# A change to a kernel

A Trainium2 kernel in raw Bass. Each change is traced through the code before it is run; then its result is given, and at the end why.

## The inputs

From the reference program:

~~~python
kernel_name = 'mk_recurrent_d2_jaxref_r4_91b905'
~~~

The reference program's inputs, by name, type and shape:

~~~text
L0_attn_x: float32 [4, 2048, 256]
L0_attn_w_qkv: float32 [768, 256]
L0_attn_w_out: float32 [256, 256]
L0_attn_b_out: float32 [256]
L0_ffn_gate_w: float32 [16, 256]
L0_ffn_We1: float32 [16, 127, 256]
L0_ffn_be1: float32 [16, 127]
L0_ffn_We3: float32 [16, 127, 256]
L0_ffn_be3: float32 [16, 127]
L0_ffn_We2: float32 [16, 255, 128]
L0_ffn_be2: float32 [16, 255]
L0_ffn_Ws1: float32 [255, 256]
L0_ffn_bs1: float32 [255]
L0_ffn_Ws3: float32 [255, 256]
L0_ffn_bs3: float32 [255]
L0_ffn_Ws2: float32 [255, 256]
L0_ffn_bs2: float32 [255]
L1_attn_W_q: float32 [256, 256]
L1_attn_W_k: float32 [256, 256]
L1_attn_W_v: float32 [256, 256]
L1_attn_W_o: float32 [256, 256]
L1_attn_gn_weight: float32 [256]
L1_attn_gn_bias: float32 [256]
L1_ffn_w_gate: float32 [704, 256]
L1_ffn_w_up: float32 [704, 256]
L1_ffn_w_down: float32 [256, 704]
~~~

## The kernel

This version passes the check below. Parts that the changes do not touch are left out, as marked.

~~~python
from contextlib import ExitStack
import math
import numpy as np
import concourse.bass as bass
from concourse import mybir
ALU = mybir.AluOpType
ACT = mybir.ActivationFunctionType
AX = mybir.AxisListType.X
F32, F16, BF16, I32 = mybir.dt.float32, mybir.dt.float16, mybir.dt.bfloat16, mybir.dt.int32
P = 128
D = 256
C = D // P
BATCH, SEQ = 4, 2048
TOK = BATCH * SEQ
TILES = TOK // P
TB = SEQ // P
G = 4
GROUPS = TILES // G
H, DH = 16, 16
E, TOPK = 16, 2
# ... lines 21 to 27 left out
FF = 704
FFC = -(-FF // P)
BLK = 16
SUB = 64
# ... lines 32 to 34 left out
Y_SCALE, ST_SCALE = 2.0 ** -4, 2.0 ** -8
WS = 64.0
# ... lines 37 to 42 left out
PAIR_STEPS = -(-(SLOT_TILES // EXPERT_TILES + EXPERT_LAG) // WORDS) * WORDS
PACK = {}
# ... lines 45 to 49 left out
PACKQ = {"q": (0, D), "out": (D, D)}
# ... lines 51 to 53 left out
BIAS = {"e": (0, E * EB), "s13": (E * EB, 2 * SINTER), "s2": (E * EB + 2 * SINTER, OUTW),
# ... lines 55 to 65 left out
LATE = GUW + (2 * FF // P + FFC) * D
class Tile:
    def __init__(self, n, slot, pair, slot4=None):
        self.n, self.slot, self.pair, self.slot4 = n, slot, pair, slot4
# ... lines 70 to 81 left out
def pipeline(eng, count, stages, slots=LAG, head=None):
    depth = max(skew for skew, _ in stages)
    start = depth + (slots if head is None else head) + (count - depth) % slots
    def step(i, c):
        for skew, stage in stages:
            k = c - skew
            if i is None and 0 <= k < count:
                stage(Tile(k, k % LAG, k // LAG, k % slots))
            elif i is not None:
                stage(Tile(slots * i + k, k % LAG, slots // LAG * i + k // LAG, k % slots))
    for s in range(min(start, count)):
        step(None, s)
    if count > start:
        with eng.Fori(0, (count - start) // slots) as i:
            for r in range(slots):
                step(i, start + r)
    for s in range(count, count + depth):
        step(None, s)
# ... lines 100 to 112 left out
class Phase(ExitStack):
# ... lines 114 to 121 left out
    def sb(self, name, shape, dt=F32):
        return self.enter_context(self.nc.sbuf_tensor(f"{self.name}_{name}", shape, dt))
    def sem(self, name):
        self.used.append(self.nc.alloc_semaphore(name=f"{self.name}_{name}"))
        return self.used[-1]
    def sems(self, names):
        return [self.sem(n) for n in names.split()]
    def slot_sems(self, name):
        return [self.sem(f"{name}{u}") for u in range(LAG)]
# ... lines 131 to 133 left out
def through(eng, passed):
    eng.sem_inc(passed, 1)
# ... lines 136 to 141 left out
class SplitWeights:
    def __init__(self, ph, loads, jobs, stages=None):
        self.loads, self.jobs = loads, jobs
        self.stages = stages or [ph.sb(f"stage{n}", list(src.shape)) for n, (src, _, _) in enumerate(jobs)]
        self.landed_at = [ph.sem(f"stage{n}") for n in range(len(jobs))]
        self.const, self.hi, self.lo = ph.sems("wconst whi wlo")
    def sp_load(self, sp):
        for stage, ready, (src, _, _) in zip(self.stages, self.landed_at, self.jobs):
            sp.dma_start(stage[:], src).then_inc(ready, 16)
        for dst, src in self.loads:
            sp.dma_start(dst, src).then_inc(self.const, 16)
# ... lines 153 to 170 left out
class Quant:
    MAGIC = 2.0 ** 22
    LEAST = 1.5 * 2.0 ** 22
    def __init__(self, ph, name, width, scale, work=None, rstep=None):
        self.width, self.blocks, self.scale_out = width, width // BLK, scale
        sb = lambda n, w, dt=F32: ph.sb(f"{name}_{n}", [P, LAG, w], dt)
# ... lines 177 to 186 left out
        (self.am, self.st, self.rs, self.v, self.mg, self.up, self.q, self.xq, self.hi, self.lo, self.filled) = (
            ph.sem(f"{name}_{n}") for n in "amax step rstep v magic up q xq hi lo filled".split())
# ... lines 189 to 244 left out
        act.activation(out, self.shaped(t, out), ACT.Copy, scale=self.scale_out).then_inc(self.hi, 1)
# ... lines 246 to 289 left out
class WeightRounding:
# ... lines 291 to 294 left out
    def __init__(self, ph, ps, w_dram, ident, GU, DN):
        self.w_dram, self.ident = w_dram, ident
# ... lines 297 to 301 left out
        self.s_win = [ph.sem(f"win{n}") for n in range(self.STEPS)]
        self.s_turn, self.s_evac = ph.sems("wturn wevac")
        self.bank = ps[:, 7, :].bitcast(F16)
        self.groups = []
        for part in range(2):
# ... lines 307 to 312 left out
        for at, src, cs in ((0, self.dn_hi, range(0, 4)), (4, self.dn_hi, range(4, 8)), (8, self.dn_hi, range(8, both)),
                            (both, self.dn_lo, range(0, 3)), (both + 3, self.dn_lo, range(3, FFC))):
            self.groups.append((DN[:, at:at + len(cs), :],
                                [src[:, t, c * P:(c + 1) * P] for c in cs for t in range(self.DN_TILES)]))
# ... lines 317 to 354 left out
    def pe_turn(self, pe, n):
# ... lines 356 to 358 left out
        for k, tile in enumerate(self.groups[n][1]):
            ins = pe.transpose(self.bank[:, k * P:(k + 1) * P], tile, self.ident[:])
        ins.then_inc(self.s_turn, 1)
    def act_evacuate(self, act, n):
        dst, tiles = self.groups[n]
        act.wait_ge(self.s_turn, n + 1)
        src = self.bank[:, 0:len(tiles) * P]
        if n >= self.gu_groups:
            src = src.rearrange("p (c m) -> p c m", m=D)
        act.activation(dst, src, ACT.Copy).then_inc(self.s_evac, 1)
def phase_norm_ffn(nc, ps, x_dram, mhalf, xT_all, xq_T, GU, DN, W1, apart, loads, jobs):
    half, both, K, U = FF // 2, 2 * FF // P, 11, 2
    PAIRS = TILES // U
    with Phase(nc, "ffn") as ph:
# ... lines 373 to 389 left out
        at = [FF + u * 64 for u in range(2 * LAG)]
        fq = QuantApart(ph, "fq", FF, 1.0, work=[spare[:, 0:FF]],
                        rstep=[spare[:, at[u]:at[u] + FF // BLK] for u in range(LAG)])
        nq = QuantLeast(ph, "nq", U * D, 1.0, work=[ps[:, 7, :]],
                   rstep=[spare[:, at[LAG + u]:at[LAG + u] + U * D // BLK] for u in range(LAG)])
        least = spare[:, at[-1] + 64:at[-1] + 128]
        fq.least = nq.least = least
        stage = nq.val[:].rearrange("p u k -> p (u k)")
        s_xin, s_turn, s_qturn, s_hT = (ph.slot_sems(n) for n in ("xin", "turn", "qturn", "hT"))
        s_sum, s_sq, s_ve, s_rstd, s_shift, s_xn, s_hi, s_lo, s_pass = ph.sems(
            "sum sq ve rstd shift xn hi lo pass")
        s_up, s_th, s_h = ([ph.sem(f"{n}{k}") for k in range(2)] for n in ("up", "th", "h"))
        s_upc, s_down, s_g, s_const, s_whi, s_wlo, s_least, s_away = ph.sems("upc down g const whi wlo least away")
        s_stage = [ph.sem(f"stage{n}") for n in range(len(jobs))]
# ... lines 404 to 406 left out
        def _(sp):
# ... lines 408 to 411 left out
            def turn_x(p):
                sp.wait_ge(s_lo, done(p))
                sp.dma_start_transpose(xT_all[:, U * p.n:U * p.n + U].rearrange("p k c m -> p (k c) m"),
                                       flat(x16[:, p.slot])).then_inc(s_turn[p.slot], 16)
            def turn_q(p):
# ... lines 417 to 419 left out
                if p.n == PAIRS - 1:
                    for u in range(LAG):
                        sp.wait_ge(s_turn[u], 16 * (PAIRS // LAG))
                        sp.wait_ge(s_qturn[u], 16 * (PAIRS // LAG))
                    for dst, src in loads:
                        sp.dma_start(dst, src).then_inc(s_const, 16)
# ... lines 426 to 435 left out
        def _(pe):
            prime(pe, *s_up, s_down)
            def project(k):
# ... lines 439 to 461 left out
            pipeline(pe, TILES, [(8, down), (0, project(0)), (0, project(1))], 4)
        @block.scalar
        def _(act):
# ... lines 465 to 490 left out
            def upper(p):
                act.wait_ge(s_xn, done(p))
                act.wait_ge(s_turn[p.slot], slot_free(p))
# ... lines 494 to 513 left out
            def weights_hi(t):
                for n, job in enumerate(jobs):
                    if isinstance(t.n, int) and t.n == TILES - 6 + 5 * n:
                        act.wait_ge(s_stage[n], 16)
                        act.activation(job[1], stage, ACT.Copy, scale=WS).then_inc(s_whi, 1)
            pipeline(act, TILES, [(K, sigmoid(0)), (K, up_copy), (6, even(lambda p: nq.act_magic(act, p))),
# ... lines 520 to 523 left out
        def _(dve):
# ... lines 525 to 542 left out
            def weights_lo(t):
                for n, job in enumerate(jobs):
                    if isinstance(t.n, int) and t.n == TILES - 6 + 5 * n:
                        dve.wait_ge(s_whi, n + 1)
                        dve.scalar_tensor_tensor(job[2], stage, WS, job[1], ALU.mult, ALU.subtract).then_inc(s_wlo, 1)
            pipeline(dve, TILES, [(K + 1, swish),
# ... lines 549 to 563 left out
        def _(pool):
# ... lines 565 to 567 left out
            def mean(p):
                pool.wait_ge(s_sum, done(p))
                pool.wait_ge(s_sq, free(p))
                through(pool, s_pass)
                pool.tensor_scalar(away[:, p.slot], sums[:, p.slot], -1 / D, None, ALU.mult).then_inc(s_away, 1)
            def rsqrt(p):
                pool.wait_ge(s_sq, done(p))
                through(pool, s_pass)
# ... lines 576 to 594 left out
            pipeline(pool, TILES, [(K + 4, lambda t: fq.pool_value(pool, t)),
# ... lines 596 to 601 left out
def phase_front(nc, ps, x_dram, ident, mhalf, mhalf8, xT_all, x16_dram, gate, scores, loads, jobs, consts, w_lo, w_hi,
                pos_lo, pos_hi, tile_expert, slots_dram, zeros, spare, b16, b_dram, B16, B_out, s_zeroed):
    fewer, rev, tile_start, padding, ones, spread = consts
    EARLY = 3 * TILES // 4
    with Phase(nc, "front") as ph:
# ... lines 607 to 628 left out
        s_xin, s_store = ([ph.sem(f"{n}{u}") for u in range(4)] for n in ("xin", "store"))
        (s_fill, s_stats, s_mv, s_ve, s_rstd, s_shift, s_xn, s_hi, s_lo, s_tr, s_eva, s_evd, s_gate, s_m, s_z, s_exp,
         s_sum, s_rsum, s_sc) = ph.sems("fill stats mv ve rstd shift xn hi lo tr eva evd gate m z exp sum rsum sc")
        (s_step, s_hit, s_cnt, s_last, s_choice, s_share, s_beyond, s_zero, s_bout, s_bin, s_digits,
         s_word) = ph.sems("step hit cnt last choice share beyond zero bout bin digits word")
# ... lines 634 to 642 left out
        def _(sp):
# ... lines 644 to 660 left out
            sp.wait_ge(s_zero, 1)
# ... lines 662 to 664 left out
            sp.wait_ge(s_zero, 3)
# ... lines 666 to 674 left out
        def _(pool):
            for dst, value in ((mhalf[:, 0:G], -0.5), (mhalf8[:], -0.5), (mhalf[:, G:2 * G], 0.5)):
                pool.memset(dst, value).then_inc(s_fill, 1)
            pool.wait_ge(s_fill, 3)
            pool.memset(zeros, 0.0).then_inc(s_zero, 1)
# ... lines 680 to 692 left out
            pool.memset(B16[:], 0.0).then_inc(s_zero, 1)
            pool.memset(B_out[:], 0.0).then_inc(s_zero, 1)
# ... lines 695 to 738 left out
        def _(pe):
            weights.wait_constants(pe)
            def turn(t):
                pe.wait_ge(s_lo, t.n + 1)
                if t.n >= 3:
                    pe.wait_ge(s_eva, t.n - 2)
                    pe.wait_ge(s_evd, t.n - 2)
                for k in range(G):
                    for c in range(2 * C):
                        at = (k % 2 * 2 * C + c) * P
                        ins = pe.transpose(trans[t.n % 3][k // 2][:, at:at + P], x16[:, t.n % 4, k, c * P:(c + 1) * P],
                                           ident[:])
                ins.then_inc(s_tr, 1)
# ... lines 752 to 764 left out
            unrolled(GROUPS, [(3, route), (2, turn)])
# ... lines 766 to 774 left out
            pe.matmul(words, digits[:, 0:1], spread[:], start=True, stop=True).then_inc(s_word, 1)
        @block.vector
        def _(dve):
# ... lines 778 to 810 left out
            def softmax(t):
# ... lines 812 to 817 left out
                dve.tensor_tensor(scores[:, :, t.n * G:(t.n + 1) * G].rearrange("p e k -> p k e"), pexp[:, u],
                                  rsum[:, u].unsqueeze(2).to_broadcast([P, G, E]), ALU.mult).then_inc(s_sc, 1)
            over_e = lambda v, s: v[:, s].unsqueeze(1).to_broadcast([P, E, s.stop - s.start])
            def folded(op, src, part, out, s):
                step(dve.tensor_tensor(part[:, 0:E // 2, s], src[:, 0:E // 2, s], src[:, E // 2:E, s], op))
# ... lines 823 to 825 left out
            def largest_of(src, best, s):
                folded(ALU.max, src, cand, best, s)
                step(dve.tensor_tensor(eq16[:, :, s], src[:, :, s], over_e(best, s), ALU.is_ge))
# ... lines 829 to 834 left out
            def between(t):
                if t.n == EARLY // G - 1:
# ... lines 837 to 840 left out
                    largest_of(scores, m1, early)
# ... lines 842 to 851 left out
            largest_of(scores, m1, later)
            ordered(c1, later)
            one_hot(c1, hot16, later)
            step(dve.scalar_tensor_tensor(rest, hot16, -4.0, scores[:], ALU.mult, ALU.add))
# ... lines 856 to 893 left out
def phase_dense(nc, ps, xT_all, w0, bias, ones2, half, kv_sum, pos_lo, pos_hi, x16_dram, slots_dram, z_dram, e_dram, E16, late, s_zeroed):
    s13, s2 = 2 * SINTER, OUTW
    ZLAG = 6
    with Phase(nc, "dense") as ph:
# ... lines 898 to 902 left out
        rows = late[:, LAG * 2 * D * 2 + 4 * 2 * D:LAG * 2 * D * 2 + 4 * 2 * D + 4 * 2 * D * 2].bitcast(F32).rearrange(
# ... lines 904 to 908 left out
        x16 = late[:, LAG * 2 * D * 2:LAG * 2 * D * 2 + 4 * 2 * D].rearrange("p (u k) -> p u k", u=4)
        junk = late[:, 0:LAG * 2 * D * 2].bitcast(F32).rearrange("p (u k d) -> p u k d", u=LAG, k=2)
# ... lines 911 to 913 left out
        (s_kv, s_sh, s_ke, s_kr, s_vhi, s_th, s_vlo, s_kp, s_u, s_s, s_khi, s_sq, s_klo, s_time, s_hhi, s_hlo,
         s_kvs, s_kvadd, s_z, s_zc, s_zsq, s_fill, s_pass, s_te, s_zfill, s_kmax) = ph.sems(
            "kv sh ke kr vhi th vlo kp u s khi sq klo time hhi hlo kvs kvadd z zc zsq fill pass te zfill kmax")
        s_hT, s_x16, s_scat = ([ph.sem(f"{n}{u}") for u in range(4)] for n in ("hT", "x16", "scat"))
        s_store = [ph.sem(f"store{u}") for u in range(4)]
        e_stage = ph.sb("e_stage", [P, 4, EQ])
        s_ehi, s_elo = ph.sems("ehi elo")
        s_eload = [ph.sem(f"eload{u}") for u in range(4)]
# ... lines 922 to 929 left out
        def _(sp):
# ... lines 931 to 934 left out
            def turn(t):
                sp.wait_ge(s_hlo, done(t))
                if t.n >= 4:
                    sp.wait_ge(s_z, t.n - 4 + LAG + 1)
                sp.dma_start_transpose(hT[:, t.n % 4], hs16[:, t.n % 4].rearrange("p k d -> p (k d)")
                                       ).then_inc(s_hT[t.n % 4], 16)
# ... lines 941 to 944 left out
            def expert_load(t):
                if t.n >= 4:
                    sp.wait_ge(s_elo, t.n - 3)
                at = quarter(t.n % 4)
                sp.dma_start(e_stage[:, t.n % 4, 0:at.stop - at.start], e_dram[t.n // 4][:, at]).then_inc(s_eload[t.n % 4], 16)
            unrolled(TILES, [(7, turn), (0, rows_in), (11, expert_load), (12, store)])
# ... lines 951 to 953 left out
        def _(pe):
            prime(pe, s_kv, s_sh, s_kvs, s_z)
            pe.wait_ge(s_fill, 2)
# ... lines 957 to 959 left out
            def project(t):
                pe.wait_ge(s_kmax, free(t))
                for c in range(C):
                    ins = split3(pe, kvp[t.slot], xk(t, c), (w0("kv", c, 0), w0("kv", c, 1)), c == 0, c == C - 1)
                ins.then_inc(s_kv, 1)
                pe.wait_ge(s_s, free(t))
# ... lines 966 to 969 left out
            def kv_product(t):
                pe.wait_ge(s_klo, done(t))
                pe.wait_ge(s_vlo, done(t))
# ... lines 973 to 991 left out
            unrolled(TILES, [(7, down), (3, kv_product), (0, project)], 4)
        @block.scalar
        def _(act):
            prime(act, s_vhi, s_ke, s_kr, s_th, s_khi, s_sq, s_hhi, s_zc, s_zsq)
            act.wait_ge(s_zfill, 1)
            def nonlinear(t):
                u = t.slot
                act.wait_ge(s_kv, done(t))
                act.wait_ge(s_kvs, free(t))
                act.activation(v16[:, u, 0, :, 0:P], kvp[u][:, D:2 * D].rearrange("p (c m) -> p c m", c=C),
                               ACT.Copy, scale=1 / WS).then_inc(s_vhi, 1)
# ... lines 1003 to 1005 left out
                act.wait_ge(s_u, free(t))
# ... lines 1007 to 1009 left out
            def key_hi(t):
# ... lines 1011 to 1013 left out
                act.wait_ge(s_s, done(t))
# ... lines 1015 to 1030 left out
            def expert_hi(t):
                at = quarter(t.slot4)
                act.wait_ge(s_eload[t.slot4], 16 * (t.n // 4) + 16)
                part = E16[:, bass.ds(t.n // 4, 1), 0, at].rearrange("p o k -> p (o k)")
                act.activation(part, e_stage[:, t.slot4, 0:at.stop - at.start], ACT.Copy, scale=WS).then_inc(s_ehi, 1)
            pipeline(act, TILES, [(8, z_out), (3, hidden_hi), (2, key_hi), (1, nonlinear), (10, expert_hi)], 4)
        @block.vector
        def _(dve):
            prime(dve, s_vlo, s_kmax, s_kp, s_u, s_s, s_klo, s_hlo)
            dve.memset(v16[:, :, 0, :, P:P + 2], 1.0).then_inc(s_fill, 1)
            dve.memset(v16[:, :, 1, :, P:P + 2], 0.0).then_inc(s_fill, 1)
            dve.wait_ge(s_fill, 2)
            def elementwise(t):
                u = t.slot
                dve.wait_ge(s_kr, done(t))
                dve.scalar_tensor_tensor(v16[:, u, 1, :, 0:P], kvp[u][:, D:2 * D].rearrange("p (c m) -> p c m", c=C),
                                         1 / WS, v16[:, u, 0, :, 0:P], ALU.mult, ALU.subtract).then_inc(s_vlo, 1)
                dve.scalar_tensor_tensor(kmax[:, u], kvp[u][:, 0:D], 1 / WS, kr[:, u], ALU.mult, ALU.add).then_inc(s_kmax, 1)
                dve.wait_ge(s_th, done(t))
                dve.scalar_tensor_tensor(u1[:, u], th[:, u], 1.0, shp[u][:, 0:SINTER], ALU.add, ALU.mult).then_inc(s_u, 1)
                dve.wait_ge(s_u, done(t))
                if not isinstance(t.n, int) or t.n >= 4:
                    dve.wait_ge(s_hhi, t.n - 4 + LAG + 1)
                dve.scalar_tensor_tensor(hs[t.slot4][:, 1:D], u1[:, u], 0.5 / WS / WS, shp[u][:, SINTER:s13],
                                         ALU.mult, ALU.mult).then_inc(s_s, 1)
# ... lines 1056 to 1069 left out
            def expert_lo(t):
                at = quarter(t.n % 4)
                dve.wait_ge(s_ehi, t.n + 1)
                hi, lo = (E16[:, t.n // 4, k, at] for k in range(2))
                dve.scalar_tensor_tensor(lo, e_stage[:, t.n % 4, 0:at.stop - at.start], WS, hi, ALU.mult,
# ... lines 1075 to 1077 left out
        def _(pool):
# ... lines 1079 to 1081 left out
            def times(n):
# ... lines 1083 to 1091 left out
                through(pool, s_pass)
# ... lines 1093 to 1096 left out
            def scatter(t):
                pool.wait_ge(s_x16[t.n % 4], 16 * (t.n // 4) + 16)
                through(pool, s_pass)
# ... lines 1100 to 1110 left out
def phase_experts(nc, ps, E16, B16, ones2, power, tile_expert, slots_dram, rows_dram, late, kv_sum, kvm16, blocks, heads):
    up, width, U = 2 * INTER, INTER + 1, EXPERT_TILES
    count = SLOT_TILES // U
    OLAG = 5
    with Phase(nc, "experts") as ph:
        gT = ph.sb("gT", [P, 3, 2 * C, 2 * U, P], F16)
        th, u1 = ph.sb("th", [P, LAG, U, INTER]), ph.sb("u1", [P, LAG, U, INTER])
        rows = late[:, 0:4 * 2 * U * D * 2].bitcast(F32).rearrange("p (u j k d) -> p u j k d", u=4, j=2, k=U)
# ... lines 1119 to 1125 left out
        masked = late[:, 0:BATCH * C * KVW * 2].bitcast(F32).rearrange("p (b c k) -> p b c k", b=BATCH, c=C)
        (s_up, s_th, s_u, s_s, s_sq, s_te, s_time, s_hhi, s_hlo, s_down, s_oc, s_osq, s_teo, s_one, s_pass,
         s_step) = ph.sems("up th u s sq te time hhi hlo down oc osq teo one pass step")
        s_gT = [ph.sem(f"gT{u}") for u in range(3)]
        s_store, s_hT = ([ph.sem(f"{n}{u}") for u in range(4)] for n in ("store", "hT"))
# ... lines 1131 to 1157 left out
        def _(pool):
            prime(pool, s_time)
            pool.wait_ge(s_one, 1)
            def times(n):
# ... lines 1162 to 1169 left out
                through(pool, s_pass)
# ... lines 1171 to 1175 left out
        def _(pe):
# ... lines 1177 to 1180 left out
            def experts(n, j):
# ... lines 1182 to 1184 left out
                held["project"] = [v // E ** k % E for k in range(U)]
# ... lines 1186 to 1188 left out
            def experts_first(t):
                if isinstance(t.n, int) and t.n < EXPERT_LAG:
                    experts(t.n, t.n % WORDS)
            def project(t):
                pe.wait_ge(s_gT[t.slot4 // 2 % 3], 16 * (t.n // 6) + 16)
                pe.wait_ge(s_s, free(t))
                for k in range(U):
                    e = held["project"][k]
                    w = lambda part, at, n: E16[:, bass.ds(e, 1), part, at:at + n].rearrange("p o n -> p (o n)")
# ... lines 1198 to 1213 left out
            pipeline(pe, count, [(EXPERT_LAG, experts_both), (0, experts_first), (EXPERT_LAG, down), (0, project)], 12)
        @block.scalar
        def _(act):
            prime(act, s_th, s_hhi, s_oc, s_osq)
            def gate(t):
                act.wait_ge(s_up, done(t))
                act.wait_ge(s_u, free(t))
# ... lines 1221 to 1235 left out
            pipeline(act, count, [(7, output), (3, hidden_hi), (1, gate)], 4)
        @block.vector
        def _(dve):
            prime(dve, s_u, s_s, s_sq, s_hlo, s_te, s_teo)
# ... lines 1240 to 1250 left out
            def square(t):
                dve.wait_ge(s_s, done(t))
# ... lines 1253 to 1267 left out
            def hidden(t):
                u = t.slot
                dve.wait_ge(s_th, done(t))
                dve.scalar_tensor_tensor(u1[:, u], th[:, u], 1.0, hp[u][:, :, 0:INTER], ALU.add, ALU.mult).then_inc(s_u, 1)
                dve.wait_ge(s_u, done(t))
                if not isinstance(t.n, int) or t.n >= 4:
                    dve.wait_ge(s_hhi, t.n - 4 + LAG + 1)
                dve.scalar_tensor_tensor(hs[t.slot4][:, :, 1:width], u1[:, u], 0.5 / WS / WS, hp[u][:, :, INTER:up],
                                         ALU.mult, ALU.mult).then_inc(s_s, 1)
# ... lines 1277 to 1279 left out
            pipeline(dve, count, [(7, out_clamp),
# ... lines 1281 to 1284 left out
def phase_attend_combine(nc, ps, xT_all, wq, B_out, ones2, ident, kvm16, x_dram, w_fp4, GU, DN, z_dram, rows_dram,
                         w_lo, w_hi, pos_lo, pos_hi, x1_dram):
    U, ROWS, SECOND, OUTS = 2, 6, 2, 3
    N, count = U * P, TILES // U
    with Phase(nc, "both") as ph:
# ... lines 1290 to 1296 left out
        s_q, s_qn, s_qe, s_qp, s_qhi, s_qlo, s_num, s_den, s_rden, s_o, s_ohi, s_olo, s_out, s_log = ph.sems(
            "q qn qe qp qhi qlo num den rden o ohi olo out log")
# ... lines 1299 to 1310 left out
        s_ga, s_store = ([ph.sem(f"{n}{u}") for u in range(ROWS)] for n in ("ga", "store"))
        s_gb = [ph.sem(f"gb{u}") for u in range(SECOND)]
        s_ss = [None] + [ph.sem(f"ss{k}") for k in (1, 2)]
        s_fill, s_grow, s_growth, s_first, s_sqr, s_diff, s_max, s_norm = ph.sems("fill grow growth first sqr diff max norm")
        s_weight, s_ob, s_y1, s_y2, s_y3, s_gate, s_sg, s_x1 = ph.sems("weight ob y1 y2 y3 gate sg x1")
        weights = WeightRounding(ph, ps, w_fp4, ident, GU, DN)
# ... lines 1317 to 1339 left out
        def _(sp):
# ... lines 1341 to 1348 left out
            def turn(t):
                sp.wait_ge(s_ohi, done(t))
                sp.wait_ge(s_olo, done(t))
                sp.wait_ge(s_out, free(t))
                sp.dma_start_transpose(oT[:, t.slot].rearrange("p k c m -> p (k c) m"),
                                       o16[:, t.slot].rearrange("p k a d -> p (k a d)")).then_inc(s_oT[t.slot], 16)
# ... lines 1355 to 1359 left out
            for i in rounds:
                attend(2 * i, [(7, turn)])
                if group(i - 1):
                    load_z(group(i - 1))
                attend(2 * i + 1, [(7, turn)])
# ... lines 1365 to 1373 left out
        def _(pe):
            prime(pe, s_q, s_num, s_out)
            def queries(t):
# ... lines 1377 to 1384 left out
                ins.then_inc(s_q, 1)
            def numerators(t):
                pe.wait_ge(s_qlo, done(t))
                pe.wait_ge(s_qhi, done(t))
                pe.wait_ge(s_o, prev(t))
                for k in range(U):
                    for c in range(C):
                        kv = [kvm16[:, t.n // (TB // U), part, c] for part in range(2)]
                        for n, (a, b) in enumerate(((0, 0), (1, 0), (0, 1))):
                            ins = pe.matmul(nps[:, k, c], q16[:, t.slot, a, c, k * P:(k + 1) * P], kv[b],
# ... lines 1395 to 1407 left out
            stages = [(8, output), (4, numerators), (0, queries)]
# ... lines 1409 to 1414 left out
        def _(pool):
            prime(pool, s_olo)
            pool.memset(power[:], -0.5).then_inc(s_fill, 1)
            pool.wait_ge(s_fill, 1)
# ... lines 1419 to 1421 left out
            def gather(t, pos, dst, slot, arrived, tiles=range(G)):
                for k in tiles:
                    at = bass.IndirectOffsetOnAxis(ap=pos[:, t.n * G + k:t.n * G + k + 1], axis=0)
                    pool.indirect_dma_start(dst[:, slot, k], None, rows_dram, at).then_inc(arrived[slot], 16)
# ... lines 1426 to 1454 left out
        def _(act):
            prime(act, s_qn, s_qe, s_qhi, s_ohi)
            weights.fq.prime_act(act)
            act.wait_ge(s_log, 1)
            def negative(t):
                act.wait_ge(s_q, done(t))
# ... lines 1461 to 1464 left out
            def query_hi(t):
                act.wait_ge(s_qp, done(t))
                act.wait_ge(s_num, free(t))
                act.activation(q16[:, t.slot, 0], qp[:, t.slot], ACT.Copy, scale=1 / WS).then_inc(s_qhi, 1)
# ... lines 1469 to 1522 left out
        def _(dve):
            prime(dve, s_qp, s_qlo, s_den, s_rden, s_o)
            dve.memset(log_ws[:], float(np.log(WS))).then_inc(s_log, 1)
            def query(t):
                u = t.slot
                dve.wait_ge(s_qe, done(t))
                dve.wait_ge(s_qhi, free(t))
                dve.wait_ge(s_qlo, free(t))
                dve.scalar_tensor_tensor(qp[:, u], qps[u], 0.0, qe[:, u], ALU.max, ALU.add).then_inc(s_qp, 1)
            def query_lo(t):
                u = t.slot
                dve.wait_ge(s_qhi, done(t))
                dve.wait_ge(s_num, free(t))
                dve.scalar_tensor_tensor(q16[:, u, 1], qp[:, u], 1 / WS, q16[:, u, 0], ALU.mult, ALU.subtract).then_inc(s_qlo, 1)
# ... lines 1537 to 1608 left out
                dve.tensor_scalar(diff[:, u, which], diff[:, u, which], EPS_T, None, ALU.max).then_inc(s_max, 1)
            stages = [(2, query), (5, divide), (3, query_lo)]
            weights.dve_begin(dve)
            for i in rounds:
                if group(i - 2):
                    second(group(i - 2), i)
                if group(i - 3):
                    third(group(i - 3), i)
                attend(2 * i, stages)
                if group(i - 4):
                    result(group(i - 4), 0)
                if group(i - 1):
                    first(group(i - 1), i)
                if group(i - 2) or group(i - 3):
                    inner(i)
                attend(2 * i + 1, stages)
                if group(i - 4):
                    result(group(i - 4), 1)
                    add_input(group(i - 4))
                if i in low_at:
                    weights.dve_low(dve, low_at[i])
                if i in rounded_at:
                    weights.dve_round(dve, rounded_at[i])
                if i in scaled_at:
                    weights.dve_scale(dve, scaled_at[i])
WRAP = 8
def after(t):
    return t.n + (WRAP + 1)
def ago(t, back):
    return t.n + (WRAP + 1 - back)
def prime_wrap(eng, *sems):
    for s in sems:
        eng.sem_inc(s, WRAP)
def phase_retention(nc, ps, xT_all, w1, tables, ident, ystat, yT_all, late):
    parity, causal, kdecay, qdecay, sdecay, keep_state = tables
    DIAG, U = 2 * D + DH, 3
    with Phase(nc, "ret") as ph:
        vpad = ph.sb("vpad", [P, U, 2 * DIAG], F16)
        v16 = ph.sb("v16", [P, U, SUBS, 2, D], F16)
        kd = ph.sb("kd", [P, U, D])
        kd16 = ph.sb("kd16", [P, U, 2, D], F16)
# ... lines 1650 to 1671 stand in the diff
            at = e * DIAG + part * D
            return vpad[:, u, at:at + D].rearrange("p (g x m) -> p g x m", x=2, m=DH)[:, :, 0]
        def all_heads(rows, u, part, lo):
            both = vpad[rows, u].rearrange("p (e k) -> p e k", e=2)
            return both[:, :, part * D + lo:part * D + lo + DH]
        @block.sync
        def _(sp):
            def spread(t):
                sp.wait_ge(s_y, ago(t, 3))
                through(sp, s_spass)
                sp.wait_ge(s_vlo, after(t))
                sp.wait_ge(s_vhi, after(t))
                for s in range(SUBS):
                    for e in range(2):
# ... lines 1686 to 1695 stand in the diff
                pe.wait_ge(s_qlo, after(t))
                pe.wait_ge(s_t1, after(t))
                if not isinstance(t.n, int) or t.n + 1 < TILES:
                    pe.wait_ge(s_qd, ago(t, -1))
                pe.wait_ge(s_p, ago(t, 1))
                for c in range(C):
                    for s in range(SUBS):
                        for n, (a, b) in enumerate(passes):
                            for r in range(4):
                                rows = slice(32 * r, 32 * r + 32)
                                col = (s * C + c) * SUB
                                ins = pe.matmul(sps[:, r, col:col + SUB],
                                                kx16[rows, t.slot4, a, c, s].rearrange("p e j -> p (e j)"),
                                                q16[rows, t.slot4, b, c, s * SUB:(s + 1) * SUB],
# ... lines 1710 to 1725 stand in the diff
                pe.wait_ge(s_p, ago(t, 1))
                pe.wait_ge(s_t1, ago(t, 1))
                through(pe, s_pass)
                for c in range(C):
                    for n, (a, b) in enumerate(passes):
                        for r in range(4):
                            for s in range(SUBS):
                                rows = slice(s * SUB, (s + 1) * SUB)
                                at = c * P + 32 * r
                                out = ups[32 * r:32 * r + 32, s, c * 2 * DH:(c + 1) * 2 * DH]
                                ins = pe.matmul(out.rearrange("p (e m) -> p e m", e=2), kd16[rows, t.slot4, a, at:at + 32],
                                                all_heads(rows, t.slot4, b, at),
                                                start=c == 0 and n == 0, stop=n == 2, skip_group_check=True)
                ins.then_inc(s_u, 1)
            def results(t):
                pe.wait_ge(s_sthi, after(t))
                pe.wait_ge(s_stlo, after(t))
                pe.wait_ge(s_phi, after(t))
# ... lines 1744 to 1751 stand in the diff
                            for r in range(4):
                                rows = slice(32 * r, 32 * r + 32)
                                col = (s * C + c) * SUB
                                pe.matmul(yps[rows, c, s * SUB:(s + 1) * SUB],
                                          v16[:, t.slot4, s, a, c * P + 32 * r:c * P + 32 * r + 32],
                                          p16[:, t.slot4, b, r, col:col + SUB],
                                          start=c == 0 and s == 0 and n == 0, stop=False, skip_group_check=True)
                for c in range(C):
                    for s in range(SUBS):
                        for n, (a, b) in enumerate(passes):
                            for r in range(4):
                                rows = slice(32 * r, 32 * r + 32)
                                ins = pe.matmul(yps[rows, c, s * SUB:(s + 1) * SUB],
                                                st16[rows, t.slot4, a, s, c * 2 * DH:(c + 1) * 2 * DH],
                                                q16[rows, t.slot4, b, c, s * SUB:(s + 1) * SUB],
                                                start=False, stop=n == 2, skip_group_check=True)
                ins.then_inc(s_y, 1)
            def project(t):
                x = xT_all[:, bass.ds(t.n, 1)].rearrange("p o c m -> p (o c) m")
                pe.wait_ge(s_vlo, ago(t, 3))
                pe.wait_ge(s_kd, ago(t, 3))
                for c in range(C):
                    ins = split3(pe, ps[:, 4 + t.slot4, :], (x[:, c], x[:, C + c]), (w1("kv", c, 0), w1("kv", c, 1)),
                                 c == 0, c == C - 1)
                ins.then_inc(s_kv, 1)
            def queries(t):
                x = xT_all[:, bass.ds(t.n, 1)].rearrange("p o c m -> p (o c) m")
                pe.wait_ge(s_qd, ago(t, 1))
                if not isinstance(t.n, int) or t.n >= 2:
                    pe.wait_ge(s_p, ago(t, 2))
                for j in range(C):
                    for c in range(C):
                        w = [w1("q", c, part, j * P, P) for part in range(2)]
                        for n, (a, b) in enumerate(passes):
# ... lines 1786 to 1792 stand in the diff
            act.wait_ge(s_zero, 2)
            def keep_result(t):
                act.wait_ge(s_y, after(t))
                act.activation(yT_all[:, bass.ds(t.n, 1)].rearrange("p o c m -> p (o c) m"), yps, ACT.Copy,
                               scale=1 / Y_SCALE).then_inc(s_yev, 1)
            def values(t):
                u = t.slot4
                act.wait_ge(s_kv, after(t))
                act.wait_ge(s_u, ago(t, 3))
                if not isinstance(t.n, int) or t.n >= U:
                    act.wait_ge(s_vx[u], 64 * (t.n // U))
                both = vps[t.slot4].rearrange("p (g e m) -> p g e m", e=2, m=DH)
                for e in range(2):
# ... lines 1806 to 1814 stand in the diff
                ins.then_inc(s_kx, 1)
# ... lines 1816 to 1822 stand in the diff
                act.wait_ge(s_y, ago(t, 3))
                act.activation(q16[:, t.slot4, 0], qd[:, t.slot4], ACT.Copy).then_inc(s_qhi, 1)
            def scores_hi(t):
                act.wait_ge(s_p, after(t))
                act.wait_ge(s_y, ago(t, 3))
                act.activation(p16[:, t.slot4, 0], pm[:, t.slot4], ACT.Copy).then_inc(s_phi, 1)
            def states_hi(t):
                u = t.slot4
                act.wait_ge(s_r1, after(t))
                act.wait_ge(s_r0, ago(t, 1))
                act.wait_ge(s_y, ago(t, 3))
                act.activation(st16[:, u, 0], state[:, u], ACT.Copy).then_inc(s_sthi, 1)
            pipeline(act, TILES, [(6, keep_result), (4, states_hi), (2, keys_hi), (1, values), (3, keys_T),
                                  (3, queries_hi), (4, scores_hi)], 3)
        @block.vector
        def _(dve):
            prime_wrap(dve, s_vlo, s_kd, s_qd, s_t0, s_r1, s_t1, s_r0, s_p, s_stat)
            dve.memset(vpad[:], 0.0).then_inc(s_zero, 1)
            dve.memset(state[:, 0, 0], 0.0).then_inc(s_zero, 1)
            dve.wait_ge(s_zero, 2)
            def masked(t):
                dve.wait_ge(s_s, after(t))
                dve.wait_ge(s_phi, ago(t, 3))
                dve.wait_ge(s_plo, ago(t, 3))
                dve.tensor_tensor(pm[:, t.slot4], sps, causal[:].unsqueeze(1).to_broadcast([P, 4, RC]),
                                  ALU.mult).then_inc(s_p, 1)
            def keys(t):
                dve.wait_ge(s_vhi, after(t))
                dve.wait_ge(s_kdhi, ago(t, 3))
                dve.wait_ge(s_kdlo, ago(t, 3))
                dve.tensor_tensor(kd[:, t.slot4], kt[t.slot4], kdecay[:], ALU.mult).then_inc(s_kd, 1)
            def values(t):
                u = t.slot4
                both = vps[t.slot4].rearrange("p (g e m) -> p g e m", e=2, m=DH)
                for e in range(2):
                    ins = dve.scalar_tensor_tensor(own_heads(u, 1, e), both[:, :, e], 1 / WS, own_heads(u, 0, e),
                                                   ALU.mult, ALU.subtract)
                ins.then_inc(s_vlo, 1)
            def queries(t):
                dve.wait_ge(s_q, after(t))
                dve.wait_ge(s_qhi, ago(t, 3))
                dve.wait_ge(s_qlo, ago(t, 3))
                dve.tensor_tensor(qd[:, t.slot4], qps, qdecay[:], ALU.mult).then_inc(s_qd, 1)
            def states(t):
                u, v = t.slot4, t.slot4
                dve.wait_ge(s_u, after(t))
                dve.wait_ge(s_r0, ago(t, 1))
                dve.scalar_tensor_tensor(told[:, u, 0], ups[:, 0], ST_SCALE, state[:, v, 0], ALU.mult,
                                         ALU.add).then_inc(s_t0, 1)
                dve.wait_ge(s_t0, after(t))
                dve.wait_ge(s_sthi, ago(t, 3))
                dve.wait_ge(s_stlo, ago(t, 3))
                dve.tensor_tensor(state[:, v, 1], told[:, u, 0], sdecay[:], ALU.mult).then_inc(s_r1, 1)
                dve.wait_ge(s_r1, after(t))
                dve.scalar_tensor_tensor(told[:, u, 1], ups[:, 1], ST_SCALE, state[:, v, 1], ALU.mult,
                                         ALU.add).then_inc(s_t1, 1)
            def next_state(t):
                u = v = t.slot4
                dve.wait_ge(s_t1, after(t))
                dve.wait_ge(s_sthi, ago(t, 2))
                dve.wait_ge(s_stlo, ago(t, 2))
                dve.scalar_tensor_tensor(state[:, (v + 1) % U, 0], told[:, u, 1], keep_state[:, bass.ds(t.n, 1)], sdecay[:],
                                         ALU.mult, ALU.mult).then_inc(s_r0, 1)
            def statistics(t):
                dve.wait_ge(s_yev, after(t))
# ... lines 1888 to 1891 left out
            pipeline(dve, TILES, [(4, masked), (1, keys), (1, values), (3, states), (2, queries), (3, next_state),
                                  (7, statistics)], 3)
        @block.gpsimd
        def _(pool):
            prime_wrap(pool, s_kdlo, s_qlo, s_plo, s_stlo)
            def keys_lo(t):
                pool.wait_ge(s_kdhi, after(t))
                pool.tensor_tensor(kd16[:, t.slot4, 1], kd[:, t.slot4], kd16[:, t.slot4, 0],
                                   ALU.subtract).then_inc(s_kdlo, 1)
            def queries_lo(t):
                u = t.slot4
                pool.wait_ge(s_qhi, after(t))
                pool.tensor_tensor(q16[:, u, 1], qd[:, u], q16[:, u, 0], ALU.subtract).then_inc(s_qlo, 1)
            def scores_lo(t):
                u = t.slot4
                pool.wait_ge(s_phi, after(t))
# ... lines 1908 to 1910 left out
            def states_lo(t):
                u = t.slot4
                pool.wait_ge(s_sthi, after(t))
                pool.tensor_tensor(st16[:, u, 1], state[:, u], st16[:, u, 0], ALU.subtract).then_inc(s_stlo, 1)
            pipeline(pool, TILES, [(4, states_lo), (2, keys_lo), (3, queries_lo), (4, scores_lo)], 3)
def phase_output(nc, ps, ystat, gn, blocks32, mhalf, yT_all, w1, x1_dram, g1_all, out_dram, late):
    BC, ROWS, TURNED = BATCH * C, 6, 3
    with Phase(nc, "out") as ph:
# ... lines 1919 to 1922 left out
        yn = late[:, 0:TURNED * C * G * P * 2].bitcast(F32).rearrange("p (u c k m) -> p u c k m", u=TURNED, c=C, k=G)
# ... lines 1924 to 1926 left out
        s_in, s_store = ([ph.sem(f"{n}{u}") for u in range(ROWS)] for n in ("in", "store"))
# ... lines 1928 to 1942 left out
        def _(pe):
# ... lines 1944 to 1947 left out
            def project(t):
# ... lines 1949 to 1958 left out
            unrolled(GROUPS, [(0, project)])
# ... lines 1960 to 2022 left out
def program(nc, a):
# ... lines 2024 to 2029 left out
    with Phase(nc, "all") as keep:
        ps = keep.enter_context(nc.psum_tensor("ps", [P, 8, 512], F32))
        ident = keep.sb("ident", [P, P], F16)
# ... lines 2033 to 2038 left out
        late = keep.sb("late", [P, LATE], F16)
        GU = late[:, 0:GUW].rearrange("p (c k n) -> p c k n", c=C, k=2)
        DN = late[:, GUW:LATE].rearrange("p (c d) -> p c d", d=D)
        with Phase(nc, "moe0") as keep0:
# ... lines 2043 to 2045 left out
            s_zeroed = keep0.sem("zeroed")
            tile_expert = keep0.sb("tile_expert", [1, PAIR_STEPS], I32)
            with Phase(nc, "l0") as l0:
# ... lines 2049 to 2051 left out
                def wq(name, c, part, lo=0, n=None):
                    at, width = PACKQ[name]
                    return Wq[:, c, part, at + lo:at + lo + (width if n is None else n)]
                with Phase(nc, "l0moe") as l0moe:
# ... lines 2056 to 2058 left out
                    def bias(name):
                        at, width = BIAS[name]
                        return B16[:, at:at + width]
                    def w0(name, c, part, lo=0, n=None):
                        at, width = PACK[name]
                        return W[:, c, part, at + lo:at + lo + (width if n is None else n)]
                    with Phase(nc, "gates") as gates:
                        b16 = gates.sb("b16", [BIAS_ROWS, 2, BIASW // BIAS_ROWS], F16)
                        scores = gates.sb("scores", [P, E, TILES])
# ... lines 2068 to 2071 left out
                        spread = gates.sb("spread", [P, PAIR_STEPS], F16)
                        constants = ((ident, "c_ident"), (ones2, "c_ones2"), (fewer, "c_fewer"), (ones, "c_ones"),
                                     (rev, "c_rev"), (tile_start, "c_tile_start"), (spread, "c_spread"),
                                     (padding, "c_padding"), (blocks2, "c_blocks"), (heads, "c_heads"))
                        phase_front(nc, ps, a["x"], ident, mhalf, mhalf8, xT_all, x16_dram,
                                    lambda c, part: w0("gate", c, part), scores, [(dst[:], a[name]) for dst, name in constants],
# ... lines 2078 to 2080 left out
                                    (fewer, rev, tile_start, padding, ones, spread), w_lo, w_hi, pos_lo, pos_hi, tile_expert,
                                    slots_dram, late[:, 0:PAD_ROWS * 2 * D],
                                    late[:, PAD_ROWS * 2 * D:PAD_ROWS * 2 * D + 4 * E * TILES], b16, b_dram, B16, B_out, s_zeroed)
                    with Phase(nc, "moe") as moe:
                        E16 = moe.sb("E16", [P, E, 2, EW + 1], F16)
                        phase_dense(nc, ps, xT_all, w0, bias, ones2, mhalf[:, G:2 * G], kv_sum, pos_lo, pos_hi, x16_dram,
                                    slots_dram, z_dram, a["e_pack"], E16, late, s_zeroed)
                        phase_experts(nc, ps, E16, B16, ones2, mhalf[:, G:2 * G].rearrange("p (k u) -> p k u", k=2),
                                      tile_expert, slots_dram, rows_dram, late, kv_sum, kvm16, blocks, heads)
                phase_attend_combine(nc, ps, xT_all, wq, B_out, ones2, ident, kvm16, a["x"], a["w_fp4"], GU, DN, z_dram,
                                     rows_dram, w_lo, w_hi, pos_lo, pos_hi, x1_dram)
        layer1(nc, a, ps, ident, mhalf, mhalf8, blocks2, xT_all, x1_dram, GU, DN, late)
def layer1(nc, a, ps, ident, mhalf, mhalf8, blocks2, xT_all, x1_dram, GU, DN, late):
    with Phase(nc, "l1") as l1:
# ... lines 2095 to 2098 left out
        at = [0]
        def place(shape):
            n, lo = math.prod(shape), at[0]
            at[0] += n
# ... lines 2103 to 2109 left out
        def w1(name, c, part, lo=0, n=None):
            at, width = PACK1[name]
            return W1[:, c, part, at + lo:at + lo + (width if n is None else n)]
        tables = ((parity, "c_parity"), (causal, "c_causal"), (kdecay, "c_kdecay"), (qdecay, "c_qdecay"),
                  (sdecay, "c_sdecay"), (keep_state, "c_keep"), (gn, "gn"))
        phase_norm_ffn(nc, ps, x1_dram, mhalf, xT_all, xq_T, GU, DN, W1, apart, [(dst, a[name]) for dst, name in tables],
                       [(a["w_pack1"][c], W1[:, c, 0], W1[:, c, 1]) for c in range(C)])
        phase_retention(nc, ps, xT_all, w1, (parity, causal, kdecay, qdecay, sdecay, keep_state), ident,
                        ystat, yT_all, late)
        phase_output(nc, ps, ystat, gn, blocks2[:, 0:P], mhalf8, yT_all, w1, x1_dram, as_float32(xq_T), a["out"], late)
def host_layout(i):
# ... lines 2121 to 2143 left out
    dist = np.arange(SUB)
    out["c_parity"] = np.tile(p // DH % 2 == np.arange(2), (1, 1)).astype(f)
    causal = (dist[None, :] >= dist[:, None]) * (ST_SCALE * np.ones((SUB, SUB)))
    out["c_causal"] = np.tile(causal, (2, RC // SUB)).astype(f)
    out["c_kdecay"] = np.tile((np.repeat(gamma, DH)[None] ** -dist[:, None].astype(float)) / WS, (2, 1)).astype(f)
    per_row = np.repeat(gamma, DH).reshape(C, P).T
    qd = per_row[:, :, None] ** dist * (Y_SCALE / ST_SCALE / np.sqrt(DH) / WS)
    out["c_qdecay"] = np.tile(qd, (1, 1, SUBS)).astype(f)
    own = p // DH % 2 == np.arange(2 * DH)[None] // DH
    out["c_sdecay"] = ((per_row ** SUB)[:, :, None] * own[:, None, :]).reshape(P, CW).astype(f)
# ... lines 2154 to 2170 left out
def kernel(**inputs):
# ... lines 2172 to 2180 left out
    return result.results[0]["out"].reshape(BATCH, SEQ, D)
~~~

## The check

Each version is built for the chip and then run in the instruction-level simulator with its race detector on. The run must end, and the outputs must be finite and agree with the reference within bounds. A version can fail by a data race, a semaphore race, a deadlock, NaN or inf, wrong values, a read of memory that it has not written, or a refusal by the build. The simulator fills memory that was never written with NaN and refuses most reads of bytes that still belong to an earlier tile.

## Change 1, to the kernel above

~~~diff
--- before.py
+++ after.py
@@ -1650,22 +1650,23 @@
         scores_w, keys_w = U * 2 * 4 * RC, U * 2 * C * P * 2
         p16 = late[:, 0:scores_w].rearrange("p (u a r k) -> p u a r k", u=U, a=2, r=4)
         kx16 = late[:, scores_w:scores_w + keys_w].rearrange("p (u a c s e j) -> p u a c s e j", u=U, a=2, c=C, s=SUBS, e=2)
+        kT = [ph.sb(f"kT{n}", [P, 2 * C, P], F16)[:] for n in range(U - 1)]
+        kT.append(late[:, scores_w + keys_w:scores_w + keys_w + 2 * C * P].rearrange("p (k m) -> p k m", m=P))
         qd = ph.sb("qd", [P, U, C, P])
         q16 = ph.sb("q16", [P, U, 2, C, P], F16)
         pm = ph.sb("pm", [P, U, 4, RC])
         told = ph.sb("told", [P, U, SUBS, CW])
         state = ph.sb("state", [P, U, SUBS, CW])
         st16 = ph.sb("st16", [P, U, 2, SUBS, CW], F16)
-        (s_fill, s_zero, s_kv, s_q, s_vhi, s_vlo, s_kd, s_qd, s_kdhi, s_kdlo, s_qhi, s_qlo, s_turn, s_kx, s_u, s_t0, s_r1,
+        (s_fill, s_zero, s_kv, s_q, s_vhi, s_vlo, s_kd, s_qd, s_kdhi, s_kdlo, s_qhi, s_qlo, s_kx, s_u, s_t0, s_r1,
          s_t1, s_r0, s_sthi, s_stlo, s_s, s_p, s_phi, s_plo, s_y, s_yev, s_stat, s_pass, s_spass) = ph.sems(
-            "fill zero kv q vhi vlo kd qd kdhi kdlo qhi qlo turn kx u t0 r1 t1 r0 sthi stlo s p phi plo y yev stat pass spass")
-        s_vx = [ph.sem(f"vx{n}") for n in range(U)]
+            "fill zero kv q vhi vlo kd qd kdhi kdlo qhi qlo kx u t0 r1 t1 r0 sthi stlo s p phi plo y yev stat pass spass")
+        s_vx, s_turn = ([ph.sem(f"{n}{u}") for u in range(U)] for n in ("vx", "turn"))
         sps = ps[:, 0:4, 0:RC]
         ups = ps[:, 0:SUBS, RC:RC + CW]
         qps = ps[:, 2, RC:2 * RC].rearrange("p (c m) -> p c m", c=C)
         kt, vps = ([ps[:, 4 + u, at:at + D] for u in range(U)] for at in (0, D))
         yps = ps[:, 7, 0:D].rearrange("p (c m) -> p c m", c=C)
-        turned = ps[:, 7, D:2 * D].bitcast(F16)
         block = ph.enter_context(nc.Block())
         passes = ((0, 0), (1, 0), (0, 1))
         def own_heads(u, part, e):
@@ -1686,10 +1687,19 @@
                         src = vpad[s * SUB:(s + 1) * SUB, t.slot4, e * 2 * D:(e + 1) * 2 * D]
                         dst = v16[e * SUB:(e + 1) * SUB, t.slot4, s].rearrange("p k d -> p (k d)")
                         sp.dma_start(dst, src).then_inc(s_vx[t.slot4], 16)
-            pipeline(sp, TILES, [(3, spread)], 3)
+            def turn(t):
+                sp.wait_ge(s_kx, ago(t, 3))
+                through(sp, s_spass)
+                sp.wait_ge(s_kdhi, after(t))
+                through(sp, s_spass)
+                sp.wait_ge(s_kdlo, after(t))
+                through(sp, s_spass)
+                sp.dma_start_transpose(kT[t.slot4], kd16[:, t.slot4].rearrange("p k d -> p (k d)")
+                                       ).then_inc(s_turn[t.slot4], 16)
+            pipeline(sp, TILES, [(3, spread), (2, turn)], 3)
         @block.tensor
         def _(pe):
-            prime_wrap(pe, s_kv, s_q, s_turn, s_u, s_s, s_y)
+            prime_wrap(pe, s_kv, s_q, s_u, s_s, s_y)
             def scores(t):
                 pe.wait_ge(s_kx, after(t))
                 pe.wait_ge(s_qhi, after(t))
@@ -1710,16 +1720,6 @@
                                                 start=c == 0 and s == 0 and n == 0, stop=n == 2,
                                                 skip_group_check=True)
                 ins.then_inc(s_s, 1)
-            def turn(t):
-                pe.wait_ge(s_kdhi, after(t))
-                pe.wait_ge(s_kdlo, after(t))
-                pe.wait_ge(s_kx, ago(t, 1))
-                pe.wait_ge(s_yev, ago(t, 3))
-                for part in range(2):
-                    for c in range(C):
-                        at = (part * C + c) * P
-                        ins = pe.transpose(turned[:, at:at + P], kd16[:, t.slot4, part, c * P:(c + 1) * P], ident[:])
-                ins.then_inc(s_turn, 1)
             def updates(t):
                 pe.wait_ge(s_vhi, after(t))
                 pe.wait_ge(s_vlo, after(t))
@@ -1744,8 +1744,6 @@
                 pe.wait_ge(s_plo, after(t))
                 pe.wait_ge(s_vx[t.slot4], 64 * (t.n // U) + 64)
                 pe.wait_ge(s_yev, ago(t, 1))
-                if not isinstance(t.n, int) or t.n + 2 < TILES:
-                    pe.wait_ge(s_kx, ago(t, -2))
                 for c in range(C):
                     for s in range(SUBS):
                         for n, (a, b) in enumerate(passes):
@@ -1786,7 +1784,7 @@
                             ins = pe.matmul(qps[:, j], w[a], x[:, b * C + c], start=c == 0 and n == 0 and j == 0,
                                             stop=c == C - 1 and n == 2, skip_group_check=True)
                 ins.then_inc(s_q, 1)
-            pipeline(pe, TILES, [(4, scores), (3, turn), (0, project), (3, updates), (2, queries), (5, results)], 3, head=0)
+            pipeline(pe, TILES, [(4, scores), (0, project), (3, updates), (2, queries), (5, results)], 3, head=0)
         @block.scalar
         def _(act):
             prime_wrap(act, s_vhi, s_kdhi, s_qhi, s_kx, s_phi, s_sthi, s_yev)
@@ -1806,9 +1804,9 @@
                     ins = act.activation(own_heads(u, 0, e), both[:, :, e], ACT.Copy, scale=1 / WS)
                 ins.then_inc(s_vhi, 1)
             def keys_T(t):
-                act.wait_ge(s_turn, after(t))
+                act.wait_ge(s_turn[t.slot4], 16 * (t.n // U) + 16)
                 act.wait_ge(s_s, ago(t, 3))
-                src = turned.rearrange("p (k j) -> p k j", j=SUB)
+                src = kT[t.slot4].rearrange("p k (s j) -> p (k s) j", j=SUB)
                 for e in range(2):
                     ins = act.activation(kx16[:, t.slot4].rearrange("p a c s e j -> p (a c s) e j")[:, :, e], src,
                                          ACT.Copy, scale=parity[:, e:e + 1])
@@ -1816,7 +1814,8 @@
             def keys_hi(t):
                 act.wait_ge(s_kd, after(t))
                 act.wait_ge(s_u, ago(t, 3))
-                act.wait_ge(s_turn, ago(t, 3))
+                if not isinstance(t.n, int) or t.n >= U:
+                    act.wait_ge(s_turn[t.slot4], 16 * (t.n // U))
                 act.activation(kd16[:, t.slot4, 0], kd[:, t.slot4], ACT.Copy).then_inc(s_kdhi, 1)
             def queries_hi(t):
                 act.wait_ge(s_qd, after(t))
~~~

### Trace

**Step 1. The diff, hunk by hunk.**
- Hunk 1: adds `kT`, three fp16 buffers [128, 4, 128]. Two are new SBUF tensors and one is a view of `late` at `scores_w + keys_w`. `s_turn` becomes three per-slot semaphores. `turned`, in PSUM bank 7, goes.
- Hunk 2: SP gains `turn` (skew 2), a DMA transpose of `kd16` into `kT`. `s_turn` leaves PE's `prime_wrap`.
- Hunk 3: PE's `turn` is deleted, with its waits on `s_kdhi`, `s_kdlo`, `s_kx`, `s_yev`.
- Hunk 4: PE's `results` loses its wait on `s_kx, ago(t, -2)`.
- Hunk 5: `(3, turn)` leaves PE's pipeline, where it stood ahead of `(3, updates)`.
- Hunk 6: ACT's `keys_T` waits on the slot's `s_turn` and reads `kT`.
- Hunk 7: ACT's `keys_hi` waits on the slot's `s_turn`, guarded for `t.n >= U`.

**Step 2. Space and layout of `kT`.** Does the third buffer fit in `late`? With RC read as 256, `scores_w` is 3·2·4·256 = 6144 and `keys_w` is 3·2·2·128·2 = 3072, so the view covers 9216 to 9728. `LATE` is `GUW` + (11 + 6)·256 = `GUW` + 4352. `GUW` and RC stand in omitted lines; a `GUW` of 2·2·1408 = 5632 gives 9984, which holds it. The two SBUF tensors cost 1 KiB per partition each; the phase's total cannot be formed. The view starts at byte 18432 of `late`, a multiple of 32. The transpose sends column k·128 + p of `kd16` to `kT[p, k, :]`, with k = part·C + c, the order that `turned` had. `"p k (s j) -> p (k s) j"` gives the same eight blocks of 64. The layout agrees.

**Step 3. Legality of the transpose.** It is issued from SP, is 2-byte, reads 128 partitions and writes SBUF. The DMA page of the Trainium skill allows the plain transpose only from SP or ACT and warns that two transposing streams corrupt each other. Here every transpose of the phase is issued from SP, so there is one stream. `spread` issues ordinary copies, which that page leaves unrestricted beside a transpose.

**Step 4. `s_turn` counts.** For t = 0, 1, 2, `keys_T` waits for 16 on slots 0, 1, 2. For t = 3 it waits for 32 on slot 0. For t = 63 (slot 0, 63 // 3 = 21) it waits for 352, the 22nd transpose on that slot. `keys_hi(3)` waits for 16, that is, turn(0). The next DMA on a slot waits for `s_kdhi, after(t)`, which follows `keys_hi(t)`, so two DMAs never share a semaphore in flight. No prime is needed and none remains. These counts hold.

**Step 5. WAR on `kT` and reads of `kd16` by the DMA.** SP's `turn(t)` waits for `s_kx` ≥ t + 6. With the prime of 8, that means keys_T(t−3) is complete, and its increment is on the second of two in-order activations. `s_kdhi` and `s_kdlo` at t + 9 mean that both halves of `kd16` are written. `through` only increments `s_spass`, which no printed line waits on. The transpose itself is ordered on both sides.

**Step 6. Deadlock?** At its step c, ACT's `keys_T(c−3)` needs SP's turn(c−3). That needs keys_hi(c−3) from ACT step c−1, keys_lo(c−3) from Pool step c−1, and spread(c−4) already issued. spread(c−4) needs y(c−7), which PE issues at step c−2 once scores(c−6) has kx(c−6) from ACT step c−3. ACT's `values(c−1)` needs spread(c−4), behind turn(c−4), which needs keys_hi(c−4) from ACT step c−2. Every dependency points to an earlier step, so no cycle appears.

**Step 7. Bank 7.** The dropped `s_kx, ago(t, -2)` kept `results` off bank 7 while `turned` was being read. With `turned` gone, only `yps` lives there, and `s_yev, ago(t, 1)` orders `results(t)` after keep_result(t−1). Dropping that wait is consistent.

**Step 8. What else did PE's `turn` order?** Its first lines were `pe.wait_ge(s_kdhi, after(t))` and `pe.wait_ge(s_kdlo, after(t))`. In the old pipeline it ran at skew 3, ahead of `updates` at skew 3, so turn(t) held the queue before updates(t). Does `updates` have those waits itself? It opens with `s_vhi, after(t)` and `s_vlo, after(t)`. The printed text continues directly at `pe.wait_ge(s_p, ago(t, 1))`, `pe.wait_ge(s_t1, ago(t, 1))` and `through(pe, s_pass)`. The hunk's old range ends at line 1725 and the text resumes there, so no line is hidden between. None of these waits names `s_kdhi` or `s_kdlo`, yet its matmuls read `kd16[rows, t.slot4, a, at:at + 32]` for a = 0 and 1.

**Step 9. Is the order supplied transitively on a middle trip?** At PE step c the order is scores(c−4), project(c), updates(c−3). scores(c−4) waits for `s_qhi` and `s_qlo` of c−4. On ACT, queries_hi(c−4) is in step c−1, after keys_hi(c−3) in that step. On Pool, queries_lo(c−4) is in step c−1, after keys_lo(c−3). Completion of the later instruction, on a FIFO engine, covers the earlier one; for GpSimd the skill's pages give per-core FIFO and completion by all eight cores. So at c = 10, updates(6) is covered by scores(6)'s waits on qhi(6) and qlo(6), which follow the halves of tile 7. That covers tile c−3 = 7 exactly; tile 6 named in this sentence should read tile 7. The same holds through the last trip, c = 66: scores(62) covers updates(63).

**Step 10. First trip.** updates(0) runs at c = 3. scores(−1) does not exist, because `0 <= k < count` skips it. PE's earlier work is project(0), project(1), project(2), queries(0) and project(3). project(3) waits for `s_vlo` and `s_kd` at 9, that is, DVE's vlo(0) and kd(0). queries(0) is met by the prime. updates(0) waits for vhi(0), vlo(0), and primed values of `s_p` and `s_t1`. vhi(0) is in ACT step 1, while keys_hi(0) is in ACT step 2 and waits for kd(0). keys_lo(0) on Pool follows that. Nothing PE has waited on implies either write.

So PE reads both halves of `kd16` slot 0 while ACT's keys_hi(0) and Pool's keys_lo(0) are unordered with it. If the matmul wins, it reads bytes of `kd16` that are not yet written. In either timing no chain of semaphores joins the accesses.

**Step 11. Weighing.** The transpose, its counts, its layout and the freed bank close. The fault is the pair of waits lost with PE's `turn`: later tiles inherit an order from `scores`, but tile 0 has none. The missing order exists on every schedule, so the race detector should report PE's read of `kd16` against the ACT or Pool write. A read of `kd16` bytes that are not yet written is possible only if the matmul runs early. The forecast is a failure by a data race on `kd16` slot 0 at updates(0).

Verdict before the run: it fails with a data race (chance of passing: 5 in 100).

### Result

The version failed with a data race.

~~~text
RaceCondition: Single-core race (core 0)
READ(ret_kd16) without proper synchronization with prior op WRITE(ret_kd16) which is Activation instruction #2205, but this READ is only synchronized with Activation instructions through #2204.
Prior Instruction I-25441 : ACT Activation wait:S[ret_u]>=6 out=[dt.float16@ret_kd16_set:[[1536, 128], [1, 256]]] in=[dt.float32@ret_kd_set:[[768, 128], [1, 256]], 0, 1, 0] func=ActivationFunctionType.Copy  update:S[ret_kdhi]++1
Current Instruction I-22985 :  PE Matmult out=[dt.float32@ps_set+256:[[4096, 32], [1, 32]]] in=[dt.float16@ret_vpad_set:[[3168, 64], [528, 2], [1, 16]], dt.float16@ret_kd16_set:[[1536, 64], [1, 32]]] start_tensor_calc=True stop_tensor_calc=False tile_size=(64, 32) tile_position=(0, 0) 
~~~

## Trying a fix

Steps 8 and 10 found this fault. The Activation I-25441 (#2205) waits `ret_u` >= 6, which is `ago(t, 3)` at t = 0: `keys_hi(0)`. The `PE Matmult` I-22985 reads `kd16` in `updates(0)`, synchronised only through #2204. `updates` must itself wait on `s_kdhi` and `s_kdlo`.

~~~diff
--- before.py
+++ after.py
@@ -1722,4 +1722,6 @@
                 ins.then_inc(s_s, 1)
             def updates(t):
+                pe.wait_ge(s_kdhi, after(t))
+                pe.wait_ge(s_kdlo, after(t))
                 pe.wait_ge(s_vhi, after(t))
                 pe.wait_ge(s_vlo, after(t))
~~~

With the prime of 8, the two waits require the ACT and Pool halves of tile t before any matmul of `updates(t)`, tile 0 included. Both producers depend only on updates and transposes three tiles back, so no cycle forms, and uncounted later increments follow the counted ones on their own engines. The remaining risk is a second fault that the first one hid, in the DMA transpose or the view of `late`; the printed counts give no sign of one. Chance of passing: 88 in 100.

The patched version passed the check.

The message names only the ACT write; that Pool's write was unordered too follows from the code. The passing run shows that the two waits together are enough; it does not test each wait alone, and the patched version was not run on a chip. The patch cures the fault and gives up no part of the change. "Both producers depend only on updates and transposes three tiles back" is false: `keys_hi` also waits for `s_kd, after(t)` and `keys_lo` for `s_kdhi, after(t)`. "`updates` must itself wait" is too strong: an earlier place in PE's queue would serve, as in the passing kernel. By the code, the wait on `s_kdlo` alone would also reach both halves, since `keys_lo(t)` waits for `s_kdhi, after(t)`.

## Why change 1 failed

The rule comes from the message: a read on one engine needs a wait that reaches the other engine's write. The Trainium skill's architecture page likewise calls unsynchronised access by two engines a real hazard. Before the change, PE's `turn` stood ahead of `updates` in the queue, and its two waits protected the read. A chip could multiply stale `kd16` bytes for tile 0 (not run).

The trace in hindsight. The forecast was right, and by the real cause. Steps 8 and 10 decided it.

Step 9's "updates(6)" is false: at c = 10 it is `updates(7)`, as its next sentence corrects. The other numbers recount: 9728, 352, the waits at 9.

Step 2 took RC as 256 and guessed `GUW` as 5632. The message's `ps_set+256`, the start of `ups`, settles RC; `GUW` stays unseen, though the patched version passed with the same `kT`. That pass leaves the simulator with no objection to the transpose, the `s_turn` counts or bank 7 (steps 3 to 7). Step 10's early read was not seen in any run.

To carry over. When a stage is deleted from an engine's queue, list its waits and check that each later stage that relied on them is still ordered after the same accesses, by its own wait or through another chain of waits. Run the first trip separately, since a skipped stage there supplies no order.
